# A change to a kernel

A Trainium2 kernel in Tile for eight cores. Each change is traced through the code before it is run; then its result is given, and at the end why.

## The reference

~~~python
import numpy as np
import jax
import jax.numpy as jnp
def _softmax(x, axis=-1):
    return jax.nn.softmax(x, axis=axis)
def _gelu(x):
    return jax.nn.gelu(x, approximate=True)
def _silu(x):
    return jax.nn.silu(x)
def _sigmoid(x):
    return jax.nn.sigmoid(x)
def _layernorm(x, axis=-1, eps=1e-05):
    m = jnp.mean(x, axis=axis, keepdims=True)
    v = jnp.var(x, axis=axis, keepdims=True)
    return (x - m) / jnp.sqrt(v + eps)
def _scatter_add(tgt, idx, src, axis=0):
    return tgt.at[idx].add(src)
def _segment_sum(src, seg, n):
    return jax.ops.segment_sum(src, seg, n)
kernel_name = 'mk_seq_postln_d1_jaxref_r4_233e1b'
def setup_float32(seed: int=0):
    np.random.seed(seed)
    _w = jnp.asarray
    def _L0_attn_setup():
        import jax, jax.numpy as jnp
        import numpy as np
        D_MODEL = 512
        HEADS = 16
        HEAD_DIM = D_MODEL // HEADS
        key = jax.random.key(0)
        k1, k2, k3 = jax.random.split(key, 3)
        B, S = (1, 512)
        x = jax.random.normal(k1, (B, S, D_MODEL), dtype=jnp.float32)
        Wqkv_w = jax.random.normal(k2, (D_MODEL + 2 * HEAD_DIM, D_MODEL), dtype=jnp.float32) * D_MODEL ** (-0.5)
        Wqkv_b = jnp.zeros((D_MODEL + 2 * HEAD_DIM,), dtype=jnp.float32)
        out_w = jax.random.normal(k3, (D_MODEL, D_MODEL), dtype=jnp.float32) * D_MODEL ** (-0.5)
        out_b = jnp.zeros((D_MODEL,), dtype=jnp.float32)
        return {'x': x, 'Wqkv_w': Wqkv_w, 'Wqkv_b': Wqkv_b, 'out_w': out_w, 'out_b': out_b}
    _L0_attn_in = _L0_attn_setup()
    def _L0_ffn_setup():
        import jax, jax.numpy as jnp
        import numpy as np
        B, S, D, E, FF, TOPK = (4, 512, 512, 8, 128, 2)
        key = jax.random.key(0)
        k0, k1, k2, k3, k4 = jax.random.split(key, 5)
        x = jax.random.normal(k0, (B, S, D), dtype=jnp.float32)
        router_w = jax.random.normal(k1, (E, D), dtype=jnp.float32) * 0.02
        w1 = jax.random.normal(k2, (E, D, FF), dtype=jnp.float32) * 0.02
        w2 = jax.random.normal(k3, (E, FF, D), dtype=jnp.float32) * 0.02
        w3 = jax.random.normal(k4, (E, D, FF), dtype=jnp.float32) * 0.02
        return {'x': x, 'router_w': router_w, 'w1': w1, 'w2': w2, 'w3': w3}
    _L0_ffn_in = _L0_ffn_setup()
    _d = {'L0_attn_x': _L0_attn_in['x'], 'L0_attn_Wqkv_w': _L0_attn_in['Wqkv_w'], 'L0_attn_Wqkv_b': _L0_attn_in['Wqkv_b'], 'L0_attn_out_w': _L0_attn_in['out_w'], 'L0_attn_out_b': _L0_attn_in['out_b'], 'L0_ffn_router_w': _L0_ffn_in['router_w'], 'L0_ffn_w1': _L0_ffn_in['w1'], 'L0_ffn_w2': _L0_ffn_in['w2'], 'L0_ffn_w3': _L0_ffn_in['w3']}
    _x0 = _d['L0_attn_x']
    _d['L0_attn_x'] = jax.random.normal(jax.random.fold_in(jax.random.key(0), 1), (2, 2048, 512), dtype=_x0.dtype)
    del _x0
    return _d
def reference_float32(L0_attn_x, L0_attn_Wqkv_w, L0_attn_Wqkv_b, L0_attn_out_w, L0_attn_out_b, L0_ffn_router_w, L0_ffn_w1, L0_ffn_w2, L0_ffn_w3):
    def _L0_attn_ref(x, Wqkv_w, Wqkv_b, out_w, out_b):
        import jax, jax.numpy as jnp
        import numpy as np
        D_MODEL = 512
        HEADS = 16
        HEAD_DIM = D_MODEL // HEADS
        B, S, _ = x.shape
        qkv = jnp.einsum('bsd,ed->bse', x, Wqkv_w) + Wqkv_b
        q = qkv[..., :D_MODEL]
        k = qkv[..., D_MODEL:D_MODEL + HEAD_DIM]
        v = qkv[..., D_MODEL + HEAD_DIM:]
        q = q.reshape(B, S, HEADS, HEAD_DIM)
        scale = 1.0 / np.sqrt(HEAD_DIM)
        scores = jnp.einsum('bqhd,bkd->bhqk', q, k) * scale
        min_val = jnp.finfo(scores.dtype).min
        causal = jnp.tril(jnp.ones((S, S), dtype=bool))
        scores = jnp.where(causal[None, None], scores, min_val)
        attn = jax.nn.softmax(scores, axis=-1)
        ctx = jnp.einsum('bhqk,bkd->bqhd', attn, v)
        ctx = ctx.reshape(B, S, D_MODEL)
        out = jnp.einsum('bsd,ed->bse', ctx, out_w) + out_b
        return out
    def _L0_ffn_ref(x, router_w, w1, w2, w3):
        import jax, jax.numpy as jnp
        import numpy as np
        B, S, D, E, FF, TOPK = (4, 512, 512, 8, 128, 2)
        bsz, seq, dim = x.shape
        num_experts = router_w.shape[0]
        x_flat = x.reshape(-1, dim)
        expert_scores = x_flat @ router_w.T
        top_scores, selected = jax.lax.top_k(expert_scores, TOPK)
        top_scores = jax.nn.softmax(top_scores.astype(jnp.float32), axis=-1).astype(x.dtype)
        flat_expert_idx = selected.reshape(-1)
        num_tokens_per_expert = jnp.bincount(flat_expert_idx, length=num_experts)
        sorted_indices = jnp.argsort(flat_expert_idx, stable=True)
        scatter_indices = sorted_indices // TOPK
        x_gathered = x_flat[scatter_indices]
        scores_sorted = top_scores.reshape(-1)[sorted_indices]
        xb = x_gathered.astype(jnp.bfloat16)
        gs = num_tokens_per_expert.astype(jnp.int32)
        w1b = w1.astype(jnp.bfloat16)
        w2b = w2.astype(jnp.bfloat16)
        w3b = w3.astype(jnp.bfloat16)
        x1 = jax.lax.ragged_dot(xb, w1b, gs)
        x3 = jax.lax.ragged_dot(xb, w3b, gs)
        h = jax.nn.silu(x1) * x3
        routed = jax.lax.ragged_dot(h, w2b, gs).astype(x.dtype)
        weighted = routed * scores_sorted[:, None]
        out_flat = jnp.zeros_like(x_flat).at[scatter_indices].add(weighted)
        return out_flat.reshape(bsz, seq, dim)
    x = L0_attn_x
    x = _layernorm(x + _L0_attn_ref(x, L0_attn_Wqkv_w, L0_attn_Wqkv_b, L0_attn_out_w, L0_attn_out_b), axis=-1)
    x = _layernorm(x + _L0_ffn_ref(x, L0_ffn_router_w, L0_ffn_w1, L0_ffn_w2, L0_ffn_w3), axis=-1)
    return x
_drawn_inputs = setup_float32
def setup_float32(seed=0):
    import zlib
    import numpy as np
    out = dict(_drawn_inputs(seed))
    spreads = {'L0_attn_Wqkv_b': (0.0, 0.1), 'L0_attn_out_b': (0.0, 0.1)}
    factors = {'L0_ffn_router_w': 3.723, 'L0_ffn_w1': 3.29, 'L0_ffn_w2': 3.215, 'L0_ffn_w3': 3.214}
    for name, (base, spread) in spreads.items():
        noise = np.random.default_rng([zlib.crc32(name.encode()), seed]).standard_normal(out[name].shape)
        drawn = base * np.exp(spread * noise) if base else spread * noise
        out[name] = jnp.asarray(drawn.astype(out[name].dtype))
    for name, factor in factors.items():
        out[name] = (out[name] * factor).astype(out[name].dtype)
    return out
def setup_inputs():
    return {k: jnp.asarray(v).astype(jnp.bfloat16) for k, v in setup_float32(0).items()}
def reference(**inputs):
    out = reference_float32(**{k: v.astype(jnp.float32) for k, v in inputs.items()})
    return jax.tree.map(lambda v: v.astype(jnp.bfloat16), out)
~~~

## The kernel

This version passes the check below. Parts that the changes do not touch are left out, as marked.

~~~python
from collections import deque
import numpy as np
import ml_dtypes
import concourse.bass as bass
import concourse.tile as tile
from concourse import mybir
from concourse.libnrt import PhysicalAddress, get_dma_mask_from_physical, logical_to_physical_core_id
F32 = mybir.dt.float32
F16 = mybir.dt.float16
BF = mybir.dt.bfloat16
ACTF = mybir.ActivationFunctionType
OP = mybir.AluOpType
# ... lines 13 to 19 left out
def _masks():
    m = np.zeros((4, 128, 32), np.float32)
# ... lines 22 to 28 left out
def kernel(tc, ins, outs):
# ... lines 30 to 35 left out
    PSUM = bass.MemoryType.PSUM
    mask_dram = nc.inline_tensor(_masks(), name="diag_masks")
    id16_dram = nc.inline_tensor(np.eye(128, dtype=np.float16), name="ident16")
    idb_dram = nc.inline_tensor(np.eye(128).astype(ml_dtypes.bfloat16), name="identb")
    iota_dram = nc.inline_tensor(np.tile(np.arange(8, dtype=np.float32), (128, 1)), name="iota8")
    with (
        tc.tile_pool(name="const", bufs=1) as cp,
        tc.tile_pool(name="work", bufs=2) as wp,
        tc.tile_pool(name="probs", bufs=6) as pp,
        tc.tile_pool(name="psS", bufs=3, space=PSUM) as psS,
        tc.tile_pool(name="psA", bufs=1, space=PSUM) as psA,
        tc.tile_pool(name="psM", bufs=1, space=PSUM) as psM,
    ):
        def const(shape, dt, name):
            return cp.tile(shape, dt, name=name)
        kvn = const([128, 256], F16, "kvn")
        kvall = const([128, 8, 256], F16, "kvall")
        recv = [const([128, 8, 512], BF, f"recv{s}") for s in range(4)]
# ... lines 54 to 57 left out
        ) as cc:
# ... lines 59 to 61 left out
            xt = const([128, 4, 512], BF, "xt")
            xv = x[0].rearrange("(j p c) d -> c p j d", p=128, c=4)
            wkvn = const([64, 512], BF, "wkvn")
            wqn = const([128, 4, 512], BF, "wqn")
            identb = const([128, 128], BF, "identb")
            ident16 = const([128, 128], F16, "ident16")
            bkv = const([128, 64], BF, "bkv")
            bq = const([128, 4], BF, "bq")
            mask = const([128, 32], BF, "mask")
            obb = const([128, 512], BF, "obb")
            own = const([128, 4, 512], BF, "own")
            rwn = const([8, 512], BF, "rwn")
            iota8 = const([128, 8], F32, "iota8")
            w1s = const([128, 8, 4, 128], BF, "w1s")
            w3s = const([128, 8, 4, 128], BF, "w3s")
            w2s = const([128, 8, 512], BF, "w2s")
            nc.scalar.dma_start(identb[:], idb_dram[:, :])
            nc.scalar.dma_start(wkvn[:], wqkv[512:576, :])
            nc.scalar.dma_start(ident16[:], id16_dram[:, :])
            nc.scalar.dma_start(bkv[:], bqkv[512:576].unsqueeze(0).broadcast_to([128, 64]))
            wq_v = wqkv[0:512, :].rearrange("(g p) d -> p g d", p=128)
            with tc.manual_schedule(engines={ET.SP}):
                for j in (0, 2):
                    nc.sync.dma_start(xt[:, j:j + 2, :], xv[bass.ds(c_sp, 1), :, j:j + 2, :].rearrange("o p j d -> (o p) j d"))
                nc.sync.dma_start(wqn[:, 0:2], wq_v[:, 0:2])
                with nc.allow_non_contiguous_dma(reason="small bias"):
# ... lines 88 to 90 left out
            warm = const([128, 256], BF, "warm")
# ... lines 92 to 95 left out
            ones1 = const([1, 128], BF, "ones1")
            nc.gpsimd.memset(ones1[:], 1.0)
            Vx = const([128, 4, 4, 33], F16, "Vx")
            nc.gpsimd.memset(Vx[:], 1.0)
            VM = const([128, 16, 33], F16, "VM")
            Pd = {}
            for m in range(1, 4):
                for a in range(4):
                    t = const([128, 2, 2, 128], BF, f"Pd{m}_{a}")
                    nc.gpsimd.memset(t[:, :, :, 0:32 * m], 0.0)
                    Pd[m, a] = t
# ... lines 107 to 114 stand in the diff
                cols[0] += int(np.prod(o.shape[1:])) * lhsT.shape[0] / 128
                nc.tensor.matmul(o, lhsT=lhsT, rhs=rhs, **kw)
            def tp(o, i, ident):
                cols[0] += int(np.prod(o.shape[1:]))
                nc.tensor.transpose(o, i, ident)
            def keep_warm(n):
                for _ in range(n):
                    mm(accb[:, 264:512], lhsT=warm[:, 0:128], rhs=warm[:, 0:248], start=False, stop=True, skip_group_check=True)
            man = tc.manual_schedule(engines={ET.PE, ET.Activation, ET.DVE})
            man.__enter__()
            nc.vector.memset(warm[:], 0.25)
            own_slot = [None] + [nc.vector.snap((pid_v // 4) * 4 + (pid_v + dl) % 4) for dl in range(1, 4)]
            mm(accb[:], lhsT=warm[:, 0:128], rhs=warm[:].unsqueeze(1).broadcast_to([128, 2, 256]), start=True, stop=True, skip_group_check=True)
            keep_warm(NWARM)
            xT = const([128, 4, 512], BF, "xT")
            wkvT = const([128, 4, 64], BF, "wkvT")
            wqT = const([128, 4, 512], BF, "wqT")
            ps = mtile(BF)
            for k in range(4):
                tp(ps[:, k * 64:(k + 1) * 64], wkvn[:, k * 128:(k + 1) * 128], identb[0:64, 0:64])
            nc.vector.tensor_copy(wkvT[:].rearrange("p k e -> p (k e)"), ps[:, 0:256])
            keep_warm(4)
            def halves(dst, src, g):
                if g % 2 == 0:
                    nc.scalar.copy(dst, src)
                else:
                    nc.vector.tensor_copy(dst, src)
            for j in range(4):
                if j % 2 == 0:
                    ps = sbank(BF)
                for k in range(4):
                    tp(ps[:, j % 2, k * 128:(k + 1) * 128], xt[:, j, k * 128:(k + 1) * 128], identb[:])
                halves(xT[:, :, j * 128:(j + 1) * 128], ps[:, j % 2, 0:512].rearrange("p (k t) -> p k t", k=4), j)
                keep_warm(3 if j == 1 else 0)
            def wq_t(g, ps):
                for k in range(4):
                    tp(ps[:, k * 128:(k + 1) * 128], wqn[:, g, k * 128:(k + 1) * 128], identb[:])
                halves(wqT[:, :, g * 128:(g + 1) * 128], ps[:, 0:512].rearrange("p (k e) -> p k e", k=4), g)
            keep_warm(3)
            pskv = mtile()
            for j in range(4):
                for k in range(4):
                    mm(pskv[:, j * 64:(j + 1) * 64], lhsT=xT[:, k, j * 128:(j + 1) * 128], rhs=wkvT[:, k, :],
                       start=(k == 0), stop=(k == 3), skip_group_check=True)
            nc.vector.tensor_tensor(
                kvn[:].rearrange("p (j e) -> p j e", j=4), pskv[:, 0:256].rearrange("p (j e) -> p j e", j=4),
                bkv[:].unsqueeze(1).broadcast_to([128, 4, 64]), op=OP.add)
            cc.remote_dma_broadcast_einops(kvall[:], kvn[:], remote_sem=cc.sems[0], repeat="R p f -> S p R f")
            cc.wait_inc(cc.sems[0], 16, acquire=[kvall[:]])
            KT = const([128, 4, 512], F16, "KT")
            KM = const([128, 16, 128], F16, "KM")
            QT = const([128, 4, 512], F16, "QT")
            bqf = const([128, 4], F32, "bqf")
# ... lines 168 to 180 stand in the diff
            keep_warm(2)
            ps = sbank(BF)
            wq_t(0, ps[:, 0])
# ... lines 184 to 206 stand in the diff
                    nc.vector.tensor_copy(kvm[:, dl - 1, :].unsqueeze(1), kvall[:, bass.ds(own_slot[dl], 1), :])
                    build_k(dl, kvm[:, dl - 1, :])
                return f
            xb = const([128, 4, 512], F32, "xb")
            def early_loads():
                with tc.manual_schedule(engines={ET.SP}):
                    d = nc.sync.dma_start(own[:], ow[:, :].rearrange("(k p) e -> p k e", p=128))
                    tc.add_manual_dep(d.ins, kt0.ins.name, mybir.DependencyInfo(mybir.DependencyClass.Sync, mybir.DependencyReason.DATA), reason="after the K/V exchange starts")
                    nc.sync.dma_start(rwn[:], rw[:, :])
                    nc.sync.dma_start(obb[:], ob[0:512].unsqueeze(0).broadcast_to([128, 512]))
                    nc.sync.dma_start(iota8[:], iota_dram[:, :])
                    nc.sync.dma_start(w1s[:], w1[:, :, :].rearrange("e (p k) f -> p e k f", k=4))
                for j in range(4):
                    nc.gpsimd.tensor_tensor(xb[:, j, :], xt[:, j, :], obb[:], op=OP.add)
            def late_loads():
                with tc.manual_schedule(engines={ET.SP}):
                    for dl in range(4):
                        for m in range(4):
                            nc.sync.dma_start(
                                VM[32 * dl:32 * dl + 32].rearrange("p (j m) e -> p j m e", m=4)[:, :, m, :],
                                Vx[32 * m:32 * m + 32, dl, :, :])
                    nc.sync.dma_start(w3s[:], w3[:, :, :].rearrange("e (p k) f -> p e k f", k=4))
                    nc.sync.dma_start(w2s[:], w2[:, :, :].rearrange("e p d -> p e d"))
            owT = const([128, 4, 512], BF, "owT")
# ... lines 231 to 248 stand in the diff
            out_v = out.rearrange("b (s p c) d -> b s p c d", s=4, p=128, c=4)
            def rstd(mv):
                rs = wp.tile([128, 1], F32, name="rs")
                nc.gpsimd.tensor_tensor(rs[:], mv[:, 1:2], eps[:], op=OP.add)
# ... lines 253 to 265 stand in the diff
                for g in (2 * hh, 2 * hh + 1):
                    tp(ps[:, g * 128:(g + 1) * 128], ctx[:, s, g * 128:(g + 1) * 128], ident16[:])
            def router_mm(st, ps):
                for k in range(4):
                    mm(ps[:, 0:8], lhsT=st["x1T"][:, k, :], rhs=rwT[:, k, :], start=(k == 0), stop=(k == 3))
            def router_top2(st, ps):
                sc = wp.tile([128, 8], F32, name="sc")
                nc.vector.tensor_copy(sc[:], ps[:, 0:8])
                m8 = wp.tile([128, 8], F32, name="m8")
                nc.vector.max(m8[:], sc[:])
                ix = wp.tile([128, 8], mybir.dt.uint32, name="ix")
                nc.vector.max_index(ix[:], m8[:], sc[:])
                d = wp.tile([128, 1], F32, name="d")
                nc.vector.tensor_tensor(d[:], m8[:, 1:2], m8[:, 0:1], op=OP.subtract)
                e = wp.tile([128, 1], F32, name="e")
                nc.scalar.activation(e[:], d[:], ACTF.Exp)
                ixf = wp.tile([128, 2], F32, name="ixf")
                nc.vector.tensor_copy(ixf[:], ix[:, 0:2])
                den = wp.tile([128, 1], F32, name="den")
                nc.vector.tensor_scalar(den[:], e[:], 2.0, 2.0, op0=OP.mult, op1=OP.add)
                p1 = wp.tile([128, 1], F32, name="p1")
                nc.vector.reciprocal(p1[:], den[:])
                p2 = wp.tile([128, 1], F32, name="p2")
                nc.vector.tensor_tensor(p2[:], p1[:], e[:], op=OP.mult)
                g1 = wp.tile([128, 8], F32, name="g1")
                nc.vector.tensor_scalar(g1[:], iota8[:], ixf[:, 0:1], p1[:], op0=OP.is_equal, op1=OP.mult)
                g2 = wp.tile([128, 8], F32, name="g2")
                nc.vector.tensor_scalar(g2[:], iota8[:], ixf[:, 1:2], p2[:], op0=OP.is_equal, op1=OP.mult)
# ... lines 294 to 374 stand in the diff
                ctx_t(tst, 3, 0, ps)
# ... lines 376 to 397 stand in the diff
                st["x1T"] = wp.tile([128, 4, 128], F16, name="x1T")
                nc.vector.tensor_copy(st["x1T"][:, 0:2].rearrange("p k q -> p (k q)"), pt[:, 0, 0:256])
# ... lines 400 to 431 stand in the diff
                    me = arm.logical % 8
                    dst = PhysicalAddress.from_phys(logical_to_physical_core_id(arm.logical - me), node_id=arm.node_id_4)
                    total = 0
                    for r in range(1, 8):
                        total += bin(get_dma_mask_from_physical(logical_to_physical_core_id(arm.logical - me + r), dst.phys)).count("1")
                    if me:
                        cc.remote_dma(recv[s][:, me, :], osb[:, s, :], remote_sem=cc.sems[1 + s], pid=dst.pnc, routing_id=dst.rid,
                                      dma_engine_mask=get_dma_mask_from_physical(arm.pa.phys, dst.phys))
                    else:
                        cc.wait_entry_barrier(synchronizes=[])
                        cc.wait_inc(cc.sems[1 + s], total, acquire=[recv[s][:]])
                        nc.sync.dma_start(out_v[0, s, :, 0, :], osb[:, s, :])
                        nc.sync.dma_start(out_v[0, s, :, 1:4, :], recv[s][:, 1:4, :])
                        nc.sync.dma_start(out_v[1, s, :, :, :], recv[s][:, 4:8, :])
            def width(kb):
                return 128 - 32 * kb[2] if kb[0] == "d" else 128
            def segment(s, hh, kbs, part, merge):
                gl, cur, off = [], [], 0
                for kb in kbs:
                    if off + 2 * width(kb) > 512:
                        gl.append(cur)
                        cur, off = [], 0
                    cur.append(kb)
                    off += 2 * width(kb)
                gl.append(cur)
                return [dict(s=s, hh=hh, kbs=g, first=i == 0, last=i == len(gl) - 1, part=part, merge=merge) for i, g in enumerate(gl)]
# ... lines 458 to 461 left out
            for s in (1, 0, 2, 3):
                for hh in range(2):
                    full = [("f", j, dl) for dl in range(1 if s >= 2 else 0, 4) for j in range(s)]
                    if s == 3:
                        kbs = full[:8] + [("d", s, 0), ("d", s, 1), full[8], ("d", s, 2), ("d", s, 3)]
                    else:
                        kbs = full + [("d", s, m) for m in range(4)]
                    seq += segment(s, hh, kbs, False, s >= 2)
            pacc = const([128, 2, 2, 264], F32, "pacc")
            def kT_ap(kb, r):
                if kb[0] == "f":
                    return KT[32 * r:32 * r + 32, kb[2], 128 * kb[1]:128 * kb[1] + 128]
                return KM[32 * r:32 * r + 32, 4 * kb[1] + kb[2], :]
            def scores(u):
                s, hh = u["s"], u["hh"]
                tiles = [sbank(), sbank()]
                off = 0
                for kb in u["kbs"]:
                    w = width(kb)
                    for r2 in range(2):
                        for ch in range(2):
                            r = 2 * ch + r2
                            mm(tiles[ch][:, r2, off:off + 2 * w], lhsT=kT_ap(kb, r),
                                             rhs=QT[32 * r:32 * r + 32, 2 * hh:2 * hh + 2, 128 * s + 128 - w:128 * s + 128],
                                             start=True, stop=True, skip_group_check=True)
# ... lines 487 to 489 left out
            def exps(u, tile_):
                kbs, res, off = u["kbs"], [], 0
                nf = 0
                while nf < len(kbs) and kbs[nf][0] == "f":
                    nf += 1
                if nf:
                    P = pp.tile([128, 2, nf, 2, 128], BF, name=f"P{nf}", tag="P")
                    nc.scalar.activation(P[:].rearrange("p r k g q -> p r (k g q)"), tile_[:, :, 0:256 * nf], ACTF.Exp, bias=-SHIFT, scale=SCALE)
                    res = [P[:, :, i] for i in range(nf)]
                    off = 256 * nf
                for kb in kbs[nf:]:
                    w, m = width(kb), kb[2]
                    if m == 0:
                        P = pp.tile([128, 2, 2, 128], BF, name="Pm0", tag="P")
                    else:
                        n = cnt.get(m, 0)
                        cnt[m] = n + 1
                        P = Pd[m, n % 4]
                    src = tile_[:, :, off:off + 2 * w].rearrange("p r (g q) -> p r g q", g=2)
                    nc.scalar.activation(P[:, :, :, 128 - w:128], src, ACTF.Exp, bias=-SHIFT, scale=SCALE)
                    nc.vector.tensor_tensor(P[:, :, :, 32 * m:32 * m + 32], P[:, :, :, 32 * m:32 * m + 32],
                                            mask[:].unsqueeze(1).unsqueeze(1).broadcast_to([128, 2, 2, 32]), op=OP.mult)
                    off += 2 * w
                    res.append(P[:])
                return res
            def av(u, ch, P):
                acc = accb[:, 0:264].rearrange("p (h e) -> p h e", h=8)
                for i, kb in enumerate(u["kbs"]):
                    v = Vx[:, kb[2], kb[1], :] if kb[0] == "f" else VM[:, 4 * kb[1] + kb[2], :]
                    for r2 in range(2):
                        for g in range(2):
                            h = 4 * g + 2 * ch + r2
                            mm(acc[:, h, :], lhsT=P[i][:, r2, g, :], rhs=v,
                                             start=(u["first"] and i == 0 and ch == 0 and r2 == 0 and g == 0),
                                             stop=True, skip_group_check=True)
# ... lines 525 to 529 left out
                    return
                src = acc
                if u["merge"]:
                    src = wp.tile([128, 8, 33], F32, name="accs")
                    nc.vector.tensor_tensor(src[:], acc, pacc[:, s - 2, hh, :].rearrange("p (h e) -> p h e", h=8), op=OP.add)
                rc = rec[:, s, 8 * hh:8 * hh + 8]
                nc.vector.reciprocal(rc, src[:, :, 32])
                nc.vector.tensor_tensor(ctx[:, s, 256 * hh:256 * hh + 256].rearrange("p (h d) -> p h d", h=8),
                                        src[:, :, 0:32], rc.unsqueeze(2).broadcast_to([128, 8, 32]), op=OP.mult)
                if hh == 1 and s != 3:
# ... lines 540 to 551 stand in the diff
            man.__exit__(None, None, None)
            man = tc.manual_schedule(engines={ET.PE, ET.Activation})
            man.__enter__()
            late = {2: remote_k(1), 3: remote_k(2), 4: remote_k(3)}
            early_loads()
            prev = None
            for n, u in enumerate(seq):
                cols[0] = 0
                P0 = exps(u, tiles[0])
                flush()
                P1 = exps(u, tiles[1])
                if n + 1 < len(seq):
                    tiles = scores(seq[n + 1])
                if prev:
                    av(prev[0], 1, prev[1])
                if n in late:
                    late[n]()
                if n == 4:
                    late_loads()
                if n == 5:
                    bg.extend([prep_ow(g) for g in range(4)] + [prep_rw])
# ... lines 573 to 585 stand in the diff
            man.__exit__(None, None, None)
~~~

## The check

Each version is built for the chip and then run in the instruction-level simulator with its race detector on. The run must end, and the outputs must be finite and agree with the reference within bounds. A version can fail by a data race, a semaphore race, a deadlock, NaN or inf, wrong values, a read of memory that it has not written, or a refusal by the build. The simulator fills memory that was never written with NaN and refuses most reads of bytes that still belong to an earlier tile. Tile gives a tile its slot at its first write; tiles of one tag take their slots in the order in which the code first writes them, while other ready work may be reordered; a deadlock over slots is found when the kernel is built.

## Change 1, to the kernel above

~~~diff
--- before.py
+++ after.py
@@ -107,8 +107,20 @@
             def sbank(dt=F32):
                 n = 512 if dt == F32 else 1024
                 return psS.tile([128, 2, n], dt, name="S", tag="S")
+            mbank = psM.tile([128, 512], F32, name="mbank")
+            mcount = [0]
+            deferred = []
+            def defer(f):
+                deferred.append((mcount[0], f))
+            def flush():
+                while deferred:
+                    deferred.pop(0)[1]()
             def mtile(dt=F32):
-                return psM.tile([128, 512 if dt == F32 else 1024], dt, name="M", tag="M")[:]
+                mcount[0] ^= 1
+                if any(h == mcount[0] for h, _ in deferred):
+                    flush()
+                ap = mbank[:, 256 * mcount[0]:256 * mcount[0] + 256]
+                return ap if dt == F32 else ap.bitcast(dt)
             accb = psA.tile([128, 512], F32, name="accb")
             cols = [0.0]
             def mm(o, lhsT, rhs, **kw):
@@ -168,13 +180,14 @@
             nc.vector.tensor_copy(bqf[:], bq[:])
             def build_k(dl, kv):
                 kvr = kv.rearrange("p (j e) -> p j e", j=4)
-                pst = mtile()
                 kr = wp.tile([128, 4, 4, 32], F16, name="kr")
                 nc.vector.tensor_copy(kr[:], kvr[:, :, 0:32].unsqueeze(2).broadcast_to([128, 4, 4, 32]))
-                for j in range(4):
-                    mm(pst[:, j * 128:(j + 1) * 128], lhsT=kr[:, j].rearrange("p r e -> p (r e)"),
-                       rhs=ident16[:], start=True, stop=True, skip_group_check=True)
-                inst = nc.vector.tensor_copy(KT[:, dl, :], pst)
+                for jj in range(2):
+                    pst = mtile()
+                    for j in range(2):
+                        mm(pst[:, j * 128:(j + 1) * 128], lhsT=kr[:, 2 * jj + j].rearrange("p r e -> p (r e)"),
+                           rhs=ident16[:], start=True, stop=True, skip_group_check=True)
+                    inst = nc.vector.tensor_copy(KT[:, dl, jj * 256:(jj + 1) * 256], pst)
                 nc.gpsimd.tensor_copy(Vx[:, dl, :, 0:32], kvr[:, :, 32:64])
                 nc.gpsimd.tensor_copy(KM[:, :, 32 * dl:32 * dl + 32], KT[:, dl, :].rearrange("p (b i) -> p b i", i=32))
                 return inst
@@ -184,23 +197,25 @@
             wq_t(1, ps[:, 1])
             keep_warm(3)
             kt0 = build_k(0, kvn[:])
-            def q_proj(g, ps2, act):
+            def q_proj(g, hf, act):
+                ps2 = mtile()
+                t = slice(hf * 256, hf * 256 + 256)
                 for k in range(4):
-                    mm(ps2, lhsT=wqT[:, k, g * 128:(g + 1) * 128], rhs=xT[:, k, :], start=(k == 0), stop=(k == 3))
+                    mm(ps2, lhsT=wqT[:, k, g * 128:(g + 1) * 128], rhs=xT[:, k, t], start=(k == 0), stop=(k == 3))
                 if act:
-                    nc.scalar.activation(QT[:, g, :], ps2, ACTF.Identity, bias=bqf[:, g:g + 1])
+                    nc.scalar.activation(QT[:, g, t], ps2, ACTF.Identity, bias=bqf[:, g:g + 1])
                 else:
-                    nc.vector.tensor_scalar(QT[:, g, :], ps2, bqf[:, g:g + 1], None, op0=OP.add)
-            ps = sbank()
-            q_proj(0, ps[:, 0], True)
-            q_proj(1, ps[:, 1], False)
+                    nc.vector.tensor_scalar(QT[:, g, t], ps2, bqf[:, g:g + 1], None, op0=OP.add)
+            for hf in (1, 0):
+                q_proj(0, hf, True)
+                q_proj(1, hf, False)
             def late_q():
-                ps = mtile(BF)
-                wq_t(2, ps[:, 0:512])
-                wq_t(3, ps[:, 512:1024])
+                for g in (2, 3):
+                    wq_t(g, mtile(BF))
                 keep_warm(2)
-                q_proj(2, mtile(), False)
-                q_proj(3, mtile(), False)
+                for hf in (1, 0):
+                    q_proj(2, hf, False)
+                    q_proj(3, hf, True)
             kvm = const([128, 3, 256], F16, "kvm")
             def remote_k(dl):
                 def f():
@@ -231,18 +246,17 @@
             rwT = const([128, 4, 8], BF, "rwT")
             def prep_ow(g):
                 def f():
-                    ps = psM.tile([128, 1024], BF, name="M", tag="M")
+                    ps = mtile(BF)
                     for k in range(4):
                         tp(ps[:, k * 128:(k + 1) * 128], own[:, k, g * 128:(g + 1) * 128], identb[:])
-                    nc.vector.tensor_copy(owT[:, g, :], ps[:, 0:512])
+                    nc.vector.tensor_copy(owT[:, g, :], ps)
                 return f
             def prep_rw():
-                ps = psM.tile([128, 1024], BF, name="M", tag="M")
+                ps = mtile(BF)
                 for k in range(4):
                     tp(ps[:, k * 8:(k + 1) * 8], rwn[:, bass.ds(k, 128, 4)], identb[0:8, 0:8])
                 nc.vector.tensor_copy(rwT[:].rearrange("p k e -> p (k e)"), ps[:, 0:32])
             bg = deque()
-            deferred = []
             rec = const([128, 4, 16], F32, "rec")
             ctx = const([128, 4, 512], F16, "ctx")
             osb = const([128, 4, 512], BF, "osb")
@@ -253,13 +267,9 @@
                 rs2 = wp.tile([128, 1], F32, name="rs2")
                 nc.gpsimd.tensor_tensor(rs2[:], rs[:], mhalf[:], op=OP.pow)
                 return rs2
-            def layernorm(dst, src, n=1):
-                stats = wp.tile([128, 2, 6], F32, name="stats")
-                w = 512 // n
-                for i in range(n):
-                    nc.vector.bn_stats(stats[:, i, :], src[:, i * w:(i + 1) * w])
+            def normalize(dst, src, stats):
                 mv = wp.tile([128, 2], F32, name="mv")
-                nc.vector.bn_aggr(mv[:], stats[:, 0:n, :])
+                nc.vector.bn_aggr(mv[:], stats[:])
                 rs2 = rstd(mv)
                 nc.vector.tensor_scalar(dst, src, mv[:, 0:1], rs2[:], op0=OP.subtract, op1=OP.mult)
             def ctx_t(st, s, hh, ps):
@@ -294,81 +304,99 @@
                 st["G"] = wp.tile([128, 8], F16, name="G")
                 nc.vector.tensor_tensor(st["G"][:], g1[:], g2[:], op=OP.add)
                 st["h"] = wp.tile([128, 8, 128], BF, name="h")
-            def up_mm(st, ws, eh, ps):
-                for e4 in range(4):
+            def up_mm(st, ws, es, ps):
+                for i, e in enumerate(es):
                     for k in range(4):
-                        mm(ps[:, e4 * 128:(e4 + 1) * 128], lhsT=ws[:, 4 * eh + e4, k, :], rhs=st["x1T"][:, k, :],
-                                         start=(k == 0), stop=(k == 3), skip_group_check=True)
-            def gate_mm(st, eh, ps):
-                for e4 in range(4):
-                    e = 4 * eh + e4
-                    mm(ps[:, e4 * 128:(e4 + 1) * 128], lhsT=st["G"][:, e:e + 1].broadcast_to([128, 128]), rhs=ident16[:],
-                                     start=True, stop=True, skip_group_check=True)
-            def silu_u(st, eh, ps):
+                        mm(ps[:, i * 128:(i + 1) * 128], lhsT=ws[:, e, k, :], rhs=st["x1T"][:, k, :],
+                           start=(k == 0), stop=(k == 3), skip_group_check=True)
+            def gate_tp(st, es, ps):
+                for i, e in enumerate(es):
+                    tp(ps[:, i * 128:(i + 1) * 128], st["G"][:, e:e + 1].broadcast_to([128, 128]), ident16[:])
+            def silu_u(st, ps, n):
                 th = wp.tile([128, 512], F32, name="th")
-                nc.scalar.activation(th[:], ps, ACTF.Tanh, scale=0.5)
-                st["u"] = wp.tile([128, 512], F32, name="u")
-                nc.vector.scalar_tensor_tensor(st["u"][:], th[:], 1.0, ps, op0=OP.add, op1=OP.mult)
-            def h_out(st, eh):
-                return st["h"][:, 4 * eh:4 * eh + 4, :].rearrange("p e t -> p (e t)")
-            def down_mm(st, es, ps, start):
+                nc.scalar.activation(th[:, 0:n], ps, ACTF.Tanh, scale=0.5)
+                u = wp.tile([128, 512], F32, name="u")
+                nc.vector.scalar_tensor_tensor(u[:, 0:n], th[:, 0:n], 1.0, ps, op0=OP.add, op1=OP.mult)
+                return u
+            def h_out(st, es):
+                return st["h"][:, es[0]:es[-1] + 1, :].rearrange("p e t -> p (e t)")
+            def down_mm(st, es, ps, hf, start):
                 for e in es:
-                    mm(ps, lhsT=st["h"][:, e, :], rhs=w2s[:, e, :], start=(start and e == es[0]), stop=True, skip_group_check=True)
+                    mm(ps, lhsT=st["h"][:, e, :], rhs=w2s[:, e, hf * 256:hf * 256 + 256], start=(start and e == es[0]), stop=True, skip_group_check=True)
+            def half(hf):
+                return slice(hf * 256, hf * 256 + 256)
             def post_steps(s):
-                st = {}
+                st = {"v": {}}
                 def s_ctx():
                     ps = mtile(F16)
                     ctx_t(st, s, 0, ps)
                     ctx_t(st, s, 1, ps)
                     st["ctxT"] = wp.tile([128, 4, 128], F16, name="ctxT")
-                    nc.vector.tensor_copy(st["ctxT"][:].rearrange("p g q -> p (g q)"), ps[:, 0:512])
-                def s_oproj():
-                    ps = mtile()
-                    for g in range(4):
-                        mm(ps, lhsT=st["ctxT"][:, g, :], rhs=owT[:, g, :], start=(g == 0), stop=(g == 3))
-                    y = wp.tile([128, 512], F32, name="y")
-                    nc.vector.tensor_tensor(y[:], ps, xb[:, s, :], op=OP.add)
-                    st["x1"] = wp.tile([128, 512], F16, name="x1")
-                    layernorm(st["x1"][:], y[:])
+                    nc.vector.tensor_copy(st["ctxT"][:].rearrange("p g q -> p (g q)"), ps)
+                def residual(hf, ps, y, res):
+                    if hf == 0:
+                        st["y"] = wp.tile([128, 512], F32, name=y)
+                        st["stats"] = wp.tile([128, 2, 6], F32, name="stats")
+                    nc.vector.tensor_tensor(st["y"][:, half(hf)], ps, res, op=OP.add)
+                    nc.vector.bn_stats(st["stats"][:, hf, :], st["y"][:, half(hf)])
+                def s_oproj(hf):
+                    def f():
+                        ps = mtile()
+                        for g in range(4):
+                            mm(ps, lhsT=st["ctxT"][:, g, :], rhs=owT[:, g, half(hf)], start=(g == 0), stop=(g == 3))
+                        residual(hf, ps, "y", xb[:, s, half(hf)])
+                        if hf:
+                            st["x1"] = wp.tile([128, 512], F16, name="x1")
+                            normalize(st["x1"][:], st["y"][:], st["stats"])
+                    return f
                 def s_x1t():
                     ps = mtile(F16)
                     for k in range(4):
                         tp(ps[:, k * 128:(k + 1) * 128], st["x1"][:, bass.ds(k, 128, 4)], ident16[:])
                     st["x1T"] = wp.tile([128, 4, 128], F16, name="x1T")
-                    nc.vector.tensor_copy(st["x1T"][:].rearrange("p k q -> p (k q)"), ps[:, 0:512])
+                    nc.vector.tensor_copy(st["x1T"][:].rearrange("p k q -> p (k q)"), ps)
                 def s_router():
                     ps = mtile()
                     router_mm(st, ps)
-                    deferred.append(lambda: router_top2(st, ps))
-                def s_up1(eh):
+                    defer(lambda: router_top2(st, ps))
+                def s_up1(q):
                     def f():
                         ps = mtile()
-                        up_mm(st, w1s, eh, ps)
-                        deferred.append(lambda: silu_u(st, eh, ps))
+                        up_mm(st, w1s, (2 * q, 2 * q + 1), ps)
+                        def g():
+                            st["u", q] = silu_u(st, ps, 256)
+                        defer(g)
                     return f
-                def s_up3(eh):
+                def s_up3(q):
                     def f():
                         ps = mtile()
-                        up_mm(st, w3s, eh, ps)
-                        st["v"] = wp.tile([128, 512], F32, name="v")
-                        nc.vector.tensor_tensor(st["v"][:], st["u"][:], ps, op=OP.mult)
+                        up_mm(st, w3s, (2 * q, 2 * q + 1), ps)
+                        if ("u", q) not in st:
+                            flush()
+                        if q % 2 == 0:
+                            st["v"][q // 2] = wp.tile([128, 512], BF, name="v")
+                        nc.vector.tensor_tensor(st["v"][q // 2][:, half(q % 2)], st["u", q][:, 0:256], ps, op=OP.mult)
                     return f
                 def s_gate(eh):
                     def f():
+                        es = range(4 * eh, 4 * eh + 4)
+                        ps = mtile(F16)
+                        if "G" not in st:
+                            flush()
+                        gate_tp(st, es, ps)
+                        nc.vector.tensor_tensor(h_out(st, es), st["v"][eh][:], ps, op=OP.mult)
+                    return f
+                def s_down(hf):
+                    def f():
                         ps = mtile()
-                        gate_mm(st, eh, ps)
-                        nc.vector.tensor_tensor(h_out(st, eh), st["v"][:], ps, op=OP.mult)
+                        down_mm(st, range(8), ps, hf, True)
+                        residual(hf, ps, "y2", st["x1"][:, half(hf)])
+                        if hf:
+                            normalize(osb[:, s, :], st["y"][:], st["stats"])
+                            send(s)
                     return f
-                def s_down0():
-                    st["ps"] = mtile()
-                    down_mm(st, range(4), st["ps"], True)
-                def s_down1():
-                    down_mm(st, range(4, 8), st["ps"], False)
-                    y2 = wp.tile([128, 512], F32, name="y2")
-                    nc.vector.tensor_tensor(y2[:], st["ps"], st["x1"][:], op=OP.add)
-                    layernorm(osb[:, s, :], y2[:])
-                    send(s)
-                return [s_ctx, s_oproj, s_x1t, s_router, s_up1(0), s_up3(0), s_gate(0), s_up1(1), s_up3(1), s_gate(1), s_down0, s_down1]
+                return [s_ctx, s_oproj(0), s_oproj(1), lambda: None, lambda: None, s_x1t, s_router, s_up1(0), s_up1(1), s_up3(0), s_up3(1), s_gate(0),
+                        s_up1(2), s_up1(3), s_up3(2), s_up3(3), s_gate(1), s_down(0), s_down(1)]
             tst = {}
             def tail_ctx0():
                 ps = mtile(F16)
@@ -376,22 +404,31 @@
                 tst["ctxT"] = wp.tile([128, 4, 128], F16, name="ctxT")
                 nc.vector.tensor_copy(tst["ctxT"][:, 0:2].rearrange("p g q -> p (g q)"), ps[:, 0:256])
             def tail_oproj0():
-                ps = tst["o"] = mtile()
-                mm(ps, lhsT=identb[:], rhs=xt[:, 3, :], start=True, stop=True, skip_group_check=True)
-                mm(ps, lhsT=ones1[:], rhs=obb[0:1, :], start=False, stop=True, skip_group_check=True)
-                for g in range(2):
-                    mm(ps, lhsT=tst["ctxT"][:, g, :], rhs=owT[:, g, :], start=False, stop=True, skip_group_check=True)
+                tst["o"] = [mtile(), mtile()]
+                for hf in range(2):
+                    ps = tst["o"][hf]
+                    mm(ps, lhsT=identb[:], rhs=xt[:, 3, half(hf)], start=(hf == 0), stop=True, skip_group_check=True)
+                    mm(ps, lhsT=ones1[:], rhs=obb[0:1, half(hf)], start=False, stop=True, skip_group_check=True)
+                    for g in range(2):
+                        mm(ps, lhsT=tst["ctxT"][:, g, :], rhs=owT[:, g, half(hf)], start=False, stop=True, skip_group_check=True)
             def tail():
                 st, o = tst, tst["o"]
                 pt = sbank(F16)
                 ctx_t(st, 3, 1, pt[:, 0])
                 nc.vector.tensor_copy(st["ctxT"][:, 2:4].rearrange("p g q -> p (g q)"), pt[:, 0, 256:512])
+                keep_warm(2)
+                stats = wp.tile([128, 2, 6], F32, name="stats")
                 for hf in range(2):
                     for g in (2, 3):
-                        mm(o[:, hf * 256:hf * 256 + 256], lhsT=st["ctxT"][:, g, :], rhs=owT[:, g, hf * 256:hf * 256 + 256],
-                                         start=False, stop=True, skip_group_check=True)
+                        mm(o[hf], lhsT=st["ctxT"][:, g, :], rhs=owT[:, g, half(hf)], start=False, stop=True, skip_group_check=True)
+                    nc.vector.bn_stats(stats[:, hf, :], o[hf])
+                keep_warm(10)
                 st["x1"] = wp.tile([128, 512], F16, name="x1")
-                layernorm(st["x1"][:], o, n=2)
+                mv = wp.tile([128, 2], F32, name="mv")
+                nc.vector.bn_aggr(mv[:], stats[:])
+                rs2 = rstd(mv)
+                for hf in range(2):
+                    nc.vector.tensor_scalar(st["x1"][:, half(hf)], o[hf], mv[:, 0:1], rs2[:], op0=OP.subtract, op1=OP.mult)
                 pt = sbank(F16)
                 for k in range(4):
                     tp(pt[:, k // 2, (k % 2) * 128:(k % 2) * 128 + 128], st["x1"][:, bass.ds(k, 128, 4)], ident16[:])
@@ -400,32 +437,38 @@
                 nc.scalar.copy(st["x1T"][:, 2:4].rearrange("p k q -> p (k q)"), pt[:, 1, 0:256])
                 psr = mtile()
                 router_mm(st, psr)
+                lo, hi = range(4), range(4, 8)
                 pa = sbank()
-                up_mm(st, w1s, 0, pa[:, 0])
+                up_mm(st, w1s, lo, pa[:, 0])
                 router_top2(st, psr)
-                up_mm(st, w3s, 0, pa[:, 1])
-                silu_u(st, 0, pa[:, 0])
+                up_mm(st, w3s, lo, pa[:, 1])
+                u = silu_u(st, pa[:, 0], 512)
                 pb = sbank()
-                up_mm(st, w1s, 1, pb[:, 0])
-                v0 = wp.tile([128, 512], F32, name="v")
-                nc.vector.tensor_tensor(v0[:], st["u"][:], pa[:, 1], op=OP.mult)
-                pg = sbank()
-                gate_mm(st, 0, pg[:, 0])
-                gate_mm(st, 1, pg[:, 1])
-                silu_u(st, 1, pb[:, 0])
-                nc.vector.tensor_tensor(h_out(st, 0), v0[:], pg[:, 0], op=OP.mult)
-                up_mm(st, w3s, 1, pb[:, 1])
-                v1 = wp.tile([128, 512], F32, name="v")
-                nc.vector.tensor_tensor(v1[:], st["u"][:], pg[:, 1], op=OP.mult)
-                nc.vector.tensor_tensor(h_out(st, 1), v1[:], pb[:, 1], op=OP.mult)
-                ps = mtile()
-                mm(ps, lhsT=ident16[:], rhs=st["x1"][:], start=True, stop=True, skip_group_check=True)
-                down_mm(st, range(4), ps, False)
+                up_mm(st, w1s, hi, pb[:, 0])
+                v0 = wp.tile([128, 512], BF, name="v")
+                nc.vector.tensor_tensor(v0[:], u[:], pa[:, 1], op=OP.mult)
+                pg = sbank(F16)
+                gate_tp(st, lo, pg[:, 0])
+                gate_tp(st, hi, pg[:, 1])
+                u = silu_u(st, pb[:, 0], 512)
+                nc.vector.tensor_tensor(h_out(st, lo), v0[:], pg[:, 0, 0:512], op=OP.mult)
+                up_mm(st, w3s, hi, pb[:, 1])
+                v1 = wp.tile([128, 512], F32, name="v1")
+                nc.vector.tensor_tensor(v1[:], u[:], pg[:, 1, 0:512], op=OP.mult)
+                nc.vector.tensor_tensor(h_out(st, hi), v1[:], pb[:, 1], op=OP.mult)
+                o = [mtile(), mtile()]
+                stats = wp.tile([128, 2, 6], F32, name="stats")
                 for hf in range(2):
-                    for e in range(4, 8):
-                        mm(ps[:, hf * 256:hf * 256 + 256], lhsT=st["h"][:, e, :], rhs=w2s[:, e, hf * 256:hf * 256 + 256],
-                                         start=False, stop=True, skip_group_check=True)
-                layernorm(osb[:, 3, :], ps, n=2)
+                    mm(o[hf], lhsT=ident16[:], rhs=st["x1"][:, half(hf)], start=(hf == 0), stop=True, skip_group_check=True)
+                    down_mm(st, lo, o[hf], hf, False)
+                for hf in range(2):
+                    down_mm(st, hi, o[hf], hf, False)
+                    nc.vector.bn_stats(stats[:, hf, :], o[hf])
+                mv = wp.tile([128, 2], F32, name="mv")
+                nc.vector.bn_aggr(mv[:], stats[:])
+                rs2 = rstd(mv)
+                for hf in range(2):
+                    nc.vector.tensor_scalar(osb[:, 3, half(hf)], o[hf], mv[:, 0:1], rs2[:], op0=OP.subtract, op1=OP.mult)
                 send(3)
             def send(s):
                 for arm in tc.SwitchCoreId([mybir.EngineType.Pool, mybir.EngineType.SP], n=NODE_CORES):
@@ -540,12 +583,8 @@
                     bg.extend(post_steps(s))
                 if hh == 0 and s == 3:
                     bg.extend([tail_ctx0, tail_oproj0])
-            def flush():
-                while deferred:
-                    deferred.pop(0)()
             def run_bg():
                 if bg:
-                    flush()
                     bg.popleft()()
             tiles = scores(seq[0])
             late_q()
@@ -573,13 +612,16 @@
                 if n > 5:
                     run_bg()
                 t_act = sum(4 * 2 * width(kb) / 1.2 for kb in u["kbs"])
-                keep_warm(max(0, int(np.ceil((1.0 * t_act - cols[0] - 132 * len(u["kbs"])) / 248))))
+                keep_warm(max(0, int(np.ceil((1.1 * t_act - cols[0] - 132 * len(u["kbs"])) / 248))))
                 av(u, 0, P0)
-                if len(bg) > 9:
+                if n > 5:
+                    run_bg()
+                if len(bg) > 24:
                     run_bg()
                 prev = (u, P1)
             av(prev[0], 1, prev[1])
             while bg:
+                flush()
                 run_bg()
             flush()
             tail()
~~~

### Trace

1. Hunks in order.
 - `mtile`: the "M" tag goes; one `mbank` [128,512] F32 in `psM`, handed out as alternating 256-column halves, plus `defer`/`flush`.
 - `build_k`: two passes of 256 columns of KT.
 - `q_proj`/`late_q`: 256-token halves through `mtile`.
 - `prep_ow`, `prep_rw`: outputs are now `mtile(BF)`.
 - `layernorm` becomes `normalize` with caller-made `stats`.
 - `up_mm`, `gate_tp`, `silu_u`, `down_mm`: lists of experts, half widths, the gate as a 2-byte transpose.
 - `post_steps`: 19 steps; wp tags y, y2, stats, u, th, v (now BF).
 - Tail: two-element `o`, new tag v1, `sbank(F16)` for the gate.
 - `run_bg`: no flush first, called twice per unit; limit 24.

2. Sizes. `mbank` is 512*4 = 2048 B, one bank. `sbank` stays at 2*2048 B in 3 buffers, six banks; `accb` is one: 6+1+1 = 8 banks, as before. An F32 half has 256 columns; `ap.bitcast(dt)` to a 2-byte type gives 512 columns. Users: wkvT writes 256 BF columns, pskv 4*64 = 256 F32, wq_t 512 BF, `prep_ow` copies all of `ps` (512) into `owT[:, g, :]` (512), s_ctx 4*128 = 512 F16. All fit. In wp, v falls from 2 KiB to 1 KiB per buffer and v1 adds 2 KiB: about +2 KiB net over two buffers, small growth.

3. Does a `start=True` in one half ruin the other? The Trainium skill's PSUM page says such a matmul clears bits over the whole 2 KiB bank but not data; a 2-byte transpose clears them too. Harm needs a group that still accumulates after another group's start. In q_proj, s_oproj, router_mm, up_mm and s_down, all matmuls of a group stand together in code, and PE is under `manual_schedule`, so they stay together. In `up_mm` the start for i=1 comes after i=0's four matmuls. Data already finished in the other half survives. Closed for these.

4. `tail_oproj0` holds both halves open. Trace: hf=0 uses `start=(hf == 0)`, which clears the bits of the entire bank; it writes o[0]. At hf=1 the first matmul has start False and finds o[1]'s bits clear, so it overwrites; the `ones1` and ctxT matmuls then add. Can a later start in `mbank` intervene before `mm(o[hf], ... start=False` in `tail`? The queue order is s = 1, 0, 2, 3; post_steps(2) enters before `[tail_ctx0, tail_oproj0]`, and s=3 adds no post_steps. So `tail_oproj0` is the last bank user. In `tail`, the ctx and x1 transposes go to `sbank`, and keep_warm goes to `accb`. The next `mbank` write is psr, after both x1 `tensor_scalar` reads. Closed by the placement of `psr = mtile()`.

5. Second open pair in `tail`: psr takes half h; o takes h^1 then h. `router_top2(st, psr)` precedes in code, so its read of half h is ordered before the overwrite. hf=0's identity matmul starts, `down_mm(st, lo, o[0], 0, False)` adds; hf=1's identity overwrites on clear bits, and so on. The hi loop never starts (`False`). bn_stats reads o[0] between: a synchronised read. Closed.

6. Do PE writes to one half collide with a DVE or ACT read of the other? Same bank and quadrants would be a collision if unordered. Both halves belong to one tile `mbank`, and Tile serializes any same-bank pair of two engines within a tensor. Those edges follow code order, as do PE and ACT queues under manual scheduling, so no cycle arises from them. The price is time, not correctness.

7. Can a deferred reader see an overwritten half? Let s_router take half a: `defer` stores (a, top2). s_up1(0) takes b: no entry for b, so it writes b and stores (b, silu0). s_up1(1) takes a: the match triggers `flush()`, so top2 and silu0 are emitted before the matmuls into a; then (a, silu1). s_up3(0) takes b: ("u",0) exists. s_up3(1) takes a: flush emits silu1, u1 exists, then v's second half. s_gate(0) takes b, with G present. s_up1(2) takes a, s_up1(3) takes b, s_up3(2) takes a: flush emits silu2 and silu3. s_up3(3), s_gate(1), s_down(0), s_down(1) follow. Loop flushes only come earlier. `defer` reads `mcount[0]` in the same step as its `mtile()`, so the recorded half is right, and no deferred function calls `mtile`. Closed.

8. Slots of two buffers. u0 and u1 are written, then read in up3(0) and up3(1); u2 and u3 are first written after those reads. th dies inside silu_u. v[0] is read by s_gate(0) before v[1] is written in up3(2). G, h, x1, x1T and ctxT appear once per post chain, and chains run one after another in the FIFO `bg`. stats appears twice per chain, y and y2 once each, all consumed before the next use. No third live tile, so no slot cycle. Early exchange and `send` semaphore lines are unchanged.

9. Does any step read a Python entry not yet set? s_up1 needs only x1T. h and G come from top2, guarded by `if "G" not in st: flush()`. `st["y"]` is reset at hf=0 of s_down to the y2 tile, after x1 was normalized. `range(4)` supports `es[0]` and `es[-1]`, giving h slice 0:4. Closed.

10. Gate transpose: in is `G[:, e:e+1].broadcast_to([128, 128])`, so out[f, t] = G[t, e], what the former matmul gave. Input and output are both F16, runs are 128 long and start on 4-byte boundaries, so paired writes land properly. The product with v BF has one PSUM operand. For the tail, `v1 = u*pg` then `* pb[:, 1]` also takes one PSUM operand each, and yields silu*up*gate. Rounding v to BF adds one bf16 rounding before h, which is BF anyway.

11. build_k: jj=0 writes KT columns 0:256 from j 0,1; jj=1 writes 256:512 from 2,3. `inst` is the final copy, so `kt0.ins` still exists and the KM copy on gpsimd follows both. q_proj covers `hf in (1, 0)`, both halves of QT for each g; the bias is unchanged. The s_oproj halves use matching `owT` and `xb` columns, and s_down the matching `w2s` and x1 columns. bn_stats on two halves with bn_aggr over [128,2,6] is the form the tail used before. Closed.

12. Extra `run_bg` calls: prep_ow and prep_rw enter at n=5, draining from n=6 before any post chain queued later. If a chain were queued before n=5 the order could differ, and the head of `seq` is left out. The s=1 group alone is 4 segments per hh (two full pairs; 256+192; 128+64), so its end is at unit 7 at the earliest, and av lags one unit. Prep comes first. The drain loop flushes before each remaining step.

13. Weighing: no fault was found. The riskiest new access is the pair of open accumulations in one bank in `tail_oproj0`, closed by `start=(hf == 0)` and the absence of other `mbank` users before `tail` adds to it. What remains is builder acceptance of the bitcast half and the broadcast transpose. The forecast is a pass.

Verdict before the run: it passes the check (chance of passing: 86 in 100).

### Result

The version passed the check.

## Why change 1 passed

A near version gave wrong values:

~~~text
AssertionError: relative error 2.614094e-01 > 2e-2
assert 0.26140944043924 < 0.02
~~~

From that version to this one:

~~~diff
--- before.py
+++ after.py
@@ -110,6 +110,14 @@
             mbank = psM.tile([128, 512], F32, name="mbank")
             mcount = [0]
+            deferred = []
+            def defer(f):
+                deferred.append((mcount[0], f))
+            def flush():
+                while deferred:
+                    deferred.pop(0)[1]()
             def mtile(dt=F32):
                 mcount[0] ^= 1
+                if any(h == mcount[0] for h, _ in deferred):
+                    flush()
                 ap = mbank[:, 256 * mcount[0]:256 * mcount[0] + 256]
                 return ap if dt == F32 else ap.bitcast(dt)
@@ -250,5 +258,4 @@
                 nc.vector.tensor_copy(rwT[:].rearrange("p k e -> p (k e)"), ps[:, 0:32])
             bg = deque()
-            deferred = []
             rec = const([128, 4, 16], F32, "rec")
             ctx = const([128, 4, 512], F16, "ctx")
@@ -352,5 +359,5 @@
                     ps = mtile()
                     router_mm(st, ps)
-                    deferred.append(lambda: router_top2(st, ps))
+                    defer(lambda: router_top2(st, ps))
                 def s_up1(q):
                     def f():
@@ -359,5 +366,5 @@
                         def g():
                             st["u", q] = silu_u(st, ps, 256)
-                        deferred.append(g)
+                        defer(g)
                     return f
                 def s_up3(q):
@@ -577,7 +584,4 @@
                 if hh == 0 and s == 3:
                     bg.extend([tail_ctx0, tail_oproj0])
-            def flush():
-                while deferred:
-                    deferred.pop(0)()
             def run_bg():
                 if bg:
~~~

The easiest place to break is a delayed reader of a half of `mbank`. `s_router` and `s_up1` fill a half and leave `router_top2` or `silu_u` for later, while `mtile` hands the same half out again two calls on. Tile orders accesses as the code emits them, so a reader emitted after the overwrite reads the new values without a race.

The near version used `deferred.append(...)`, and its `mtile` never looked at the list; `run_bg` did not flush either. Per unit the printed loop flushes once, then takes two background steps, and a third under `if len(bg) > 24`. With two steps, two pending readers hold different halves. With three, `s_router` (a), `s_up1(0)` (b), `s_up1(1)` (a) overwrites the router scores. Starting one step later, `s_up3(0)` writes half b before its guard `if ("u", q) not in st` flushes, so silu reads w3's product. Either gives finite wrong values, as in "relative error 2.614094e-01 > 2e-2".

Other three-step runs do the same, such as `s_up1(1)`, `s_up3(0)`, `s_up3(1)`, where the last writes the half whose silu is still pending. The message names no pair, so which readers were hit is not shown. The passing version stores the half, `deferred.append((mcount[0], f))`, and flushes in `mtile` on a match, before any matmul into it. The deciding rule comes from the code.

The trace in hindsight. The forecast was right. Step 7 decided it: it traced alternating halves through the post chain and found that a match makes `mtile` emit the pending readers first. Step 13 ranked another access as the riskiest, though the near run shows the pending readers were the exposed place. Step 12 named the extra background calls without working the `len(bg) > 24` call, which is what puts three steps between flushes; step 7's argument does not depend on that number. Step 12 noted that the head of `seq` is left out; its bound uses the s=1 group alone, and units ahead of that group only make its end later. The pass settles, for the builder and simulator, the doubts about the bitcast half and the broadcast transpose; no run on a chip is shown.

To carry over. When a rotating tile pool is replaced by halves of one tile handed out by a counter, trace each deferred reader against the next hand-out of its half under the largest number of steps between flushes: the reader must be emitted before the new writer.
